# A change to a kernel

A Trainium2 kernel in raw Bass. Each change is traced through the code before it is run; then its result is given, and at the end why.

## The inputs

The reference program's inputs, by name, type and shape:

~~~text
L0_attn_x: float32 [8, 1024, 256]
L0_attn_A: float32 [256, 16, 16]
L0_attn_Bm: float32 [256, 16]
L0_attn_Cm: float32 [256, 16]
L0_attn_Dm: float32 [256]
L0_attn_ln_w: float32 [256]
L0_attn_ln_b: float32 [256]
L0_attn_W_out: float32 [256, 256]
L0_attn_b_out: float32 [256]
L0_ffn_router_weight: float32 [8, 256]
L0_ffn_correction_bias: float32 [8]
L0_ffn_w_gate: float32 [8, 256, 128]
L0_ffn_w_up: float32 [8, 256, 128]
L0_ffn_w_down: float32 [8, 128, 256]
L0_ffn_sw_gate: float32 [256, 128]
L0_ffn_sw_up: float32 [256, 128]
L0_ffn_sw_down: float32 [128, 256]
L1_attn_w_qkv: float32 [768, 256]
L1_attn_w_o: float32 [256, 256]
L1_ffn_wg: float32 [256, 8]
L1_ffn_w1: float32 [8, 256, 1024]
L1_ffn_b1: float32 [8, 1024]
L1_ffn_w2: float32 [8, 1024, 256]
L1_ffn_b2: float32 [8, 256]
~~~

## The kernel

This version passes the check below. Parts that the changes do not touch are left out, as marked.

~~~python
import concourse.bass as bass
from concourse import mybir
from contextlib import ExitStack
class Steps:
    def __init__(self, eng, sem):
        self.eng, self.sem, self.n, self.trip, self.per, self.base, self.first = eng, sem, 0, None, 0, 0, 0
    def mark(self, ins):
        ins.then_inc(self.sem, 1)
        self.n += 1
    def value(self):
        return self.n if self.trip is None else self.trip * self.per + (self.n - self.first * self.per)
    def settle(self):
# ... lines 13 to 21 left out
def bass_ssm_moe_then_attention_moe(
    nc, x_in, A_in, Bm_in, Cm_in, Dm_in, lnw_in, lnb_in, Wout_in, bout_in, rw_in, cb_in, wg_in, wu_in,
    wd_in, swg_in, swu_in, swd_in, wqkv_in, wo_in, wgate_in, w1_in, b1_in, w2_in, b2_in, out,
):
# ... lines 26 to 29 left out
    P = 128
    NB, S, D = x_in.shape
    TB = S // P
    NT = NB * TB
    N = NB * S
    ST = A_in.shape[1]
    CG = P // ST
    NG = D // CG
    DK = D // P
    E, _, I = wg_in.shape
    H = w1_in.shape[2]
    HK = H // P
    EPS = 1e-5
    ROW = D + 3
    Q0 = 2 * NT + E
    CAP = 2 * N // E
    CT = CAP // P
    TRASH = Q0 * P
    BIG = 3e38
    TR = 4
    x_v = x_in.rearrange("b (t p) d -> b p t d", p=P)
    x_h = x_in.rearrange("b (u t p) d -> (b u) p t d", p=P, t=4)
    o_v = out.rearrange("b (t p) d -> b p t d", p=P)
    o_rows = out.rearrange("b s d -> (b s) d")
# ... lines 54 to 59 stand in the diff
    y_h = yexp[0:2 * N, :].rearrange("(h t p k) d -> h p t k d", p=P, t=4, k=2)
    disp1 = disp[0:E * CAP, :].rearrange("(n t p) c -> n p t c", p=P, t=4)
    NBLK = E * CT // 4
    ctx = ExitStack()
    with ctx:
        def sb(name, shape, dt=f32, c=ctx):
            return c.enter_context(nc.sbuf_tensor(name, shape, dt))
        def pb(name, shape, dt=f32, c=ctx):
            return c.enter_context(nc.psum_tensor(name, shape, dt))
        sems = {}
        def sem(name):
            if name not in sems:
                sems[name] = ctx.enter_context(nc.semaphore(name))
            return sems[name]
        ident = sb("ident", [P, P])
        tri = sb("tri", [P, P], bf16)
        ones_b = sb("ones_b", [P, P], bf16)
        mask8 = sb("mask8", [P, CG])
# ... lines 78 to 88 left out
        gates = sb("gates", [P, NT, 2])
        slot_u = sb("slot_u", [P, NT, 2], u32)
        tile_e = sb("tile_e", [1, Q0], i32)
        pad_u = sb("pad_u", [P, E], u32)
        pad_trash = sb("pad_trash", [P, E])
        ef = sb("ef", [P, Q0])
        vq = sb("vq", [P, Q0])
        tq = sb("tq", [P, Q0])
# ... lines 97 to 108 left out
        gt = ub[:, :, 0:NT]
        godd = ub[:, :, NT:2 * NT]
        QT = 32
        GC = 4
        kev = vb[0:CG, :, 0:P]
        cB.close()
        yb = sb("yb", [P, NT, D])
# ... lines 116 to 125 left out
        xn = sb("xn", [P, NT, ROW], f32, cX)
# ... lines 127 to 129 left out
        sgu = sb("sgu", [P, DK, 2 * I], f32, cX)
# ... lines 131 to 136 left out
        q8 = sb("q8", [P, Q0, E], f32, cW)
        cW.close()
        cW = ExitStack()
        wgu = sb("wgu", [P, E * DK, 2 * I], f32, cW)
# ... lines 141 to 147 left out
        bbd = sb("bbd", [P, NG, CG], f32, cS)
        dcg = sb("dcg", [CG, NG], f32, cS)
        cR = ExitStack()
        xt = sb("xt", [P, 4, 2, DK, P], f32, cR)
        cR.close()
        hs = sb("hs", [P, NG, NB, TB], f32, cS)
        lt = sb("lt", [P, 2 * P], f32, cS)
        cQ = ExitStack()
        rt = [sb(f"rt{i}", [P, NT, E], f32, cQ) for i in range(7)]
        mb = sb("mb", [P, NT, E], bf16, cQ)
        r1 = [sb(f"r1_{i}", [P, NT, 2], f32, cQ) for i in range(6)]
        iq = sb("iq", [P, Q0], f32, cQ)
        iq128 = sb("iq128", [P, Q0], f32, cQ)
        trq = sb("trq", [P, Q0], f32, cQ)
        nvq = sb("nvq", [P, Q0], f32, cQ)
        i64 = sb("i64", [P, NT], f32, cQ)
        se = [sb(f"se{i}", [P, E], f32, cQ) for i in range(6)]
        cQ.close()
        th = sb("th", [P, TR, CG, P], f32, cS)
        vst = sb("vst", [P, 2, P], f32, cS)
        hb = sb("hb", [P, 2, CG, NT], f32, cS)
# ... lines 169 to 177 left out
        esg = sb("esg", [P, 2, I], f32, cM)
        eh = sb("eh", [P, 2, I], f32, cM)
        ehT = sb("ehT", [P, 2, P], f32, cM)
        ey = sb("ey", [P, 2, 4, D], f32, cM)
        xr = sb("xr", [P, 4, D], f32, cM)
        sb("zgap", [P, 640], f32, cM)
        zst = sb("zst", [P, 4, 6], f32, cM)
        zmv = sb("zmv", [P, 4, 2], f32, cM)
        zvar = sb("zvar", [P, 2 * NB, 4], f32, cM)
        zrstd = sb("zrstd", [P, 2 * NB, 4], f32, cM)
        zshift = sb("zshift", [P, 2 * NB, 4], f32, cM)
        cM.close()
# ... lines 190 to 196 stand in the diff
        wg1 = sb("wg1", [P, DK, 32], f32, cE)
        sb("egap", [P, 2 * D + P], f32, cE)
        xsum = sb("xsum", [P, DK, NB, TB // 2], f32, cE)
        xtot = sb("xtot", [P, DK], f32, cE)
        vrep = sb("vrep", [P, DK, P], f32, cE)
        attr = sb("attr", [P, D], f32, cE)
        est = sb("est", [P, 4, 6], f32, cE)
        emv = sb("emv", [P, 4, 2], f32, cE)
        evar = sb("evar", [P, 4], f32, cE)
        erstd = sb("erstd", [P, 4], f32, cE)
        enb = sb("enb", [P, 4], f32, cE)
        lt1 = sb("lt1", [P, P], f32, cE)
        lg1 = sb("lg1", [P, NT, E], f32, cE)
        oh1 = sb("oh1", [P, 2, TB, E], f32, cE)
        qa = sb("qa", [P, 2, TB, E], f32, cE)
        keys = sb("keys", [P, 2, TB], f32, cE)
        tops = sb("tops", [P, 2, TB], f32, cE)
        pos = sb("pos", [P, 2, TB], f32, cE)
        fits = sb("fits", [P, 2, TB], f32, cE)
        place = sb("place", [P, 2, TB], f32, cE)
        firsts = sb("firsts", [P, TB], f32, cE)
        sgn = sb("sgn", [P, 2, TB], f32, cE)
        mb1 = sb("mb1", [P, 2, TB, E], bf16, cE)
        carry = sb("carry", [P, 2, E], f32, cE)
        slot1 = sb("slot1", [P, NT, 2], u32, cE)
        ff = sb("ff", [P, 2, NT], f32, cE)
# ... lines 223 to 228 stand in the diff
        cF = ExitStack()
        cP = ExitStack()
        w1h0, w1l0 = (sb(f"w1{x}0", [P, DK, H], f32r, cP) for x in "hl")
        w2h0, w2l0 = (sb(f"w2{x}0", [P, HK, D], f32r, cP) for x in "hl")
        cP.close()
        cP = ExitStack()
        gap1 = sb("gap1", [P, DK * H], f32, cP)
        w1_raw = sb("w1_raw", [P, DK, H], f32, cP)
        gap2 = sb("gap2", [P, HK * D], f32, cP)
        w2_raw = sb("w2_raw", [P, HK, D], f32, cP)
# ... lines 239 to 249 left out
        b1c = sb("b1c", [P, E, HK], f32, cF)
# ... lines 251 to 253 left out
        bank = [pb(f"bank{i}", [P, 512]) for i in range(8)]
# ... lines 255 to 269 left out
        NH2 = TB // 2
# ... lines 271 to 319 left out
        def _(sp):
            sp.dma_start(bcg[0:NG, :], Bm_in.rearrange("(g l) n -> g (l n)", l=CG)).then_inc(sem("state_in"), 16)
            sp.dma_start(bcg[NG:2 * NG, :], Cm_in.rearrange("(g l) n -> g (l n)", l=CG)).then_inc(sem("state_in"), 16)
            sp.dma_start(cb[:, :], cb_in.partition_broadcast(P)).then_inc(sem("cb_in"), 16)
            with nc.allow_non_contiguous_dma(reason="small"):
                def rows_in(b):
                    if b >= 4:
                        sp.wait_ge(sem("xn_done"), 2 * (b - 3))
                    sp.dma_start(xl(b), x_v[b]).then_inc(sem(f"x_in{b % 4}"), 16)
                for b in range(2):
                    rows_in(b)
                sp.wait_ge(sem("zeroed"), 1)
                for k in range(DK):
                    sp.dma_start(rw[:, k, 0:E], rw_in[:, k * P:(k + 1) * P].rearrange("e p -> p e")).then_inc(sem("rw_in"), 16)
# ... lines 334 to 344 stand in the diff
                sp.dma_start(kpad.rearrange("(a p) c -> p a c", p=P), zeros[:, 0:4 * P].rearrange("p (a c) -> p a c", a=2)).then_inc(sem("kpad_rows"), 16)
                sp.wait_ge(sem("kpad_rows"), 16)
                sp.wait_ge(sem("kernels"), 1)
                sp.dma_start(kpad[:, 0:P].rearrange("(g l) j -> l g j", l=CG), kev[:, :, :]).then_inc(sem("kpad_rows"), 16)
                sp.wait_ge(sem("kpad_rows"), 32)
                sp.wait_ge(sem("routed0"), 3)
                for k, wd in ((0, wg_in), (1, wu_in)):
                    sp.dma_start(wgu[:, :, k * I:(k + 1) * I], wd.rearrange("e (k p) i -> p (e k) i", p=P)).then_inc(sem("wgu_in"), 16)
                toep = bass.AP(kpad.tensor, 0, [[CG * 2 * P, NG], [1, P], [2 * P, CG], [1, P]])
# ... lines 354 to 359 left out
                sp.wait_ge(sem("y_ps"), NG)
                sp.wait_ge(sem("rows_stored"), 1)
                disp0 = disp[0:TRASH, :].rearrange("(u a p) c -> u p a c", p=P, a=4)
                for r in range(2):
                    sp.dma_start(er[:, r, :, :], disp0[r]).then_inc(sem(f"er_in{r}"), 16)
                    if r == 0:
                        sp.dma_start(wdn[:, :, :], wd_in.rearrange("e i d -> i e d")).then_inc(sem("wdn_in"), 16)
                sp.wait_ge(sem("wT_ps"), 3)
                for k, wd in ((0, swg_in), (1, swu_in)):
# ... lines 369 to 374 stand in the diff
                        sp.wait_ge(sem("e_idx"), t * 2 + (r - 1))
                        sp.dma_start(er[:, r, :, :], disp0[ds(t * 2 + r, 1)].rearrange("o p a c -> p (o a) c")).then_inc(sem(f"er_in{r}"), 16)
                        if r == 0:
                            sp.sem_inc(sem("xr_out"), 16)
                            sp.wait_ge(sem("xr_out"), t * 32 - 16)
                            sp.dma_start(xr[:, :, :], x_h[ds(t - 1, 1)].rearrange("o p t d -> p (o t) d")).then_inc(sem("xr_in"), 16)
# ... lines 381 to 386 stand in the diff
                def store(b):
                    sp.wait_ge(sem("att_add"), b + 1)
                    sp.dma_start(o_v[b], yb[:, b * TB:(b + 1) * TB, :]).then_inc(sem("residual_out"), 16)
# ... lines 390 to 404 stand in the diff
                for turn in range(2):
                    sp.wait_ge(sem(f"seconds{turn}"), 16 * placed(NU - 1, turn))
                def rows(n, r, first):
                    if not first:
                        sp.wait_ge(sem("fT_ps"), n - 1)
                        sp.wait_ge(sem("f_idx"), n - 1)
                    sp.dma_start(fr[:, r, :, :], disp1[ds(n, 1)].rearrange("o p t c -> p (o t) c")).then_inc(sem(f"fr_in{r}"), 16)
                rows(0, 0, True)
                rows(1, 1, True)
# ... lines 414 to 417 left out
        def _(pool):
            nc.gpsimd.memset(rw[:, :, :], 0.0).then_inc(sem("zeroed"), 1)
            for j, (ap, v) in enumerate(((ident, 0.0), (tri, 1.0), (ones_b, 1.0), (mask8, 1.0), (half_neg, -0.5), (zeros, 0.0))):
# ... lines 421 to 426 left out
            nc.gpsimd.affine_select(out=ident[:, :], in_=ident[:, :], compare_op=ALU.not_equal, fill=1.0, base=0,
# ... lines 428 to 430 left out
            nc.gpsimd.affine_select(out=mask8[:, :], in_=mask8[:, :], compare_op=ALU.is_ge, fill=0.0, base=0,
                                    pattern=[[-ST, CG]], channel_multiplier=1).then_inc(sem("consts"), 1)
            pool.wait_ge(sem("consts"), 3)
            nc.gpsimd.affine_select(out=mask8[:, :], in_=mask8[:, :], compare_op=ALU.is_gt, fill=0.0, base=ST,
                                    pattern=[[ST, CG]], channel_multiplier=-1).then_inc(sem("consts"), 1)
# ... lines 436 to 439 left out
            nc.gpsimd.iota(xn[:, :, D:D + 1], [[2 * P, NT], [0, 1]], base=0, channel_multiplier=2, **io).then_inc(sem("consts"), 1)
            nc.gpsimd.memset(xn[:, :, D + 2:D + 3], 0.0).then_inc(sem("consts"), 1)
            for b in range(NB):
                pool.wait_ge(sem("ln0_var"), b + 1)
                nc.gpsimd.tensor_tensor(rstd[:, b % 4, :], vare[:, b % 4, :], half_neg[:, :], ALU.pow).then_inc(sem("ln0_rstd"), 1)
            pool.wait_ge(sem("sig0"), NB)
            pool.wait_ge(sem("xn_done"), 2 * NB)
            nc.gpsimd.iota(iq[:, :], [[1, Q0]], base=0, channel_multiplier=0, **io).then_inc(sem("iotas"), 1)
            nc.gpsimd.iota(iq128[:, :], [[P, Q0]], base=0, channel_multiplier=0, **io).then_inc(sem("iotas"), 1)
            nc.gpsimd.iota(trq[:, :], [[P, Q0]], base=2 * N, channel_multiplier=1, **io).then_inc(sem("iotas"), 1)
            nc.gpsimd.iota(pad_trash[:, :], [[P, E]], base=TRASH, channel_multiplier=1, **io).then_inc(sem("iotas"), 1)
            nc.gpsimd.iota(i64[:, :], [[P, NT]], base=0, channel_multiplier=0, **io).then_inc(sem("iotas"), 1)
            nc.gpsimd.memset(hs[:, :, :, 0], 0.0).then_inc(sem("states"), 1)
            pool.wait_ge(sem("routed0"), 1)
            pool.wait_ge(sem("xn_done"), 2 * NB)
            pool.wait_ge(sem("filled0"), 16 * (Q0 // 2 - NT))
            for i in range(NT):
                for k in range(2):
                    nc.gpsimd.indirect_dma_start(disp, bass.IndirectOffsetOnAxis(ap=slot_u[:, i, k:k + 1], axis=0),
                                                 xn[:, i, :], None).then_inc(sem("dispatched0"), 16)
            pool.wait_ge(sem("routed0"), 2)
            for e in range(E):
                nc.gpsimd.indirect_dma_start(disp, bass.IndirectOffsetOnAxis(ap=pad_u[:, e:e + 1], axis=0),
                                             zeros[:, 0:ROW], None).then_inc(sem("dispatched0"), 16)
            pool.wait_ge(sem("dispatched0"), 16 * (2 * NT + E))
# ... lines 465 to 477 left out
            with pool.Fori(1, Q0 // 8) as t:
                results_out(t, True)
            for r in range(2):
                pool.wait_ge(sem(f"e_out{r}"), 64 * (Q0 // 8))
# ... lines 482 to 484 left out
            for k in range(2):
                nc.gpsimd.iota(ff[:, k, :], [[P, NT]], base=TRASH + k * N, channel_multiplier=1, **io).then_inc(sem("consts1"), 1)
# ... lines 487 to 493 left out
            def put1(first, last):
                for s_ in range(first, last):
# ... lines 496 to 502 left out
                    if k == 0 and i == t0 == NT // 2:
                        pool.wait_ge(sem("firsts1"), 16 * i)
                        pool.sem_inc(sem("half_dispatched"), 1)
                    nc.gpsimd.indirect_dma_start(disp, bass.IndirectOffsetOnAxis(ap=slot1[:, i, k:k + 1], axis=0),
                                                 xn[:, i, :], None).then_inc(sem(f"seconds{u % 2}" if k else "firsts1"), 16)
# ... lines 508 to 515 left out
            put1(out, 2 * NT)
            def load_w(k, e, r):
                src = (w1_v, w2_v)[k][ds(e, 1)].rearrange("o p k h -> p (o k) h")
# ... lines 519 to 555 left out
            pool.wait_ge(sem("firsts1"), 16 * NT)
# ... lines 557 to 591 left out
        def _(act):
            with nc.allow_non_contiguous_dma(reason="rows of a state matrix"):
                act.dma_start(a_in, A_in.rearrange("(g l) n m -> (l n) g m", l=CG)).then_inc(sem("state_in"), 16)
            act.wait_ge(sem("consts"), 9)
            for c in range(NG // 8):
                act.wait_ge(sem("at_ps"), c + 1)
                nc.scalar.activation(vb[:, 8 * c:8 * c + 8, P:], bank[3 + c % 2][:, :].rearrange("p (g m) -> p g m", g=8), ACT.Copy).then_inc(sem("at_bd"), 1)
            act.wait_ge(sem("bv_ps"), 2)
            nc.scalar.activation(vb[:, :, P - 1:P], bank[7][:, 2 * NG:3 * NG].unsqueeze(2), ACT.Copy).then_inc(sem("at_bd"), 1)
            def norm0(b, h):
                act.wait_ge(sem("ln0_shift"), b + 1)
                for j in range(h * NH2, (h + 1) * NH2):
                    last = nc.scalar.activation(xn[:, b * TB + j, 0:D], xl(b)[:, j, :], ACT.Identity,
                                                bias=shift0[:, b % 4, j:j + 1], scale=rstd[:, b % 4, j:j + 1])
                last.then_inc(sem("xn_done"), 1)
            def store_turn(b, h):
                n = b * NH2 + h
# ... lines 609 to 614 stand in the diff
                if b:
                    act.wait_ge(sem("lx_ps"), b)
                nc.scalar.activation(lt[:, :], bank[2][:, 0:2 * P], ACT.Copy).then_inc(sem("lt"), 1)
            def scores(b):
                act.wait_ge(sem("lx_ps"), b + 1)
                nc.scalar.activation(rt[0][:, b * TB:(b + 1) * TB, :], bank[7][:, 0:2 * P].rearrange("p (t e) -> p t e", t=TB)[:, :, 0:E],
                                     ACT.Sigmoid).then_inc(sem("sig0"), 1)
            def store_chunk(n):
                lv, g, gr = chunks[n]
                m = 1 << lv
                if n == level(LV - 1)[0][0]:
                    act.wait_ge(sem("v_done"), n)
                    nc.scalar.activation(vv[:, :, m:P], vb[:, :, m:P], ACT.Copy).then_inc(sem("v_half"), 1)
                    nc.scalar.activation(vv[:, :, P:P + 1], bc[:, NG:2 * NG].unsqueeze(2), ACT.Copy).then_inc(sem("v_half"), 1)
# ... lines 629 to 631 left out
                if u_on_act(n):
                    pu = bank[3 + 2 * (n % 2)][:, 0:gr * (m + HT)].rearrange("p (g w) -> p g w", g=gr)
                    nc.scalar.activation(ub[:, g:g + gr, P - 2 * m:P - m], pu[:, :, 0:m], ACT.Copy)
                    nc.scalar.activation(ub[:, g:g + gr, P:], pu[:, :, m:], ACT.Copy)
                nc.scalar.activation(to[:, g:g + gr, P - 2 * m:P - m], ps[:, :, 0:m], ACT.Copy)
                nc.scalar.activation(vb[:, g:g + gr, P:], ps[:, :, m:], ACT.Copy).then_inc(sem("v_done"), 1)
# ... lines 638 to 648 left out
            for c in range(NG // 4):
                act.wait_ge(sem("kp_ps"), c + 1)
                nc.scalar.activation(kev[:, 4 * c:4 * c + 4, :], bank[3 + c % 2][0:CG, :].rearrange("p (g j) -> p g j", g=4), ACT.Copy).then_inc(sem("k_out"), 1)
            for c in range(NG // 4):
                act.wait_ge(sem("kp_ps"), NG // 4 + (c + 1))
                nc.scalar.activation(pt[:, 4 * c:4 * c + 4, :], bank[5 + c % 2][:, :].rearrange("p (g j) -> p g j", g=4), ACT.Copy).then_inc(sem("pt"), 1)
            act.wait_ge(sem("state_made"), 1)
            for c in range(NG // GC):
                act.wait_ge(sem("g_ps"), c + 1)
                odd = bank[3 + c % 4][:, :].rearrange("p (g t o) -> p g t o", g=GC, o=2)[:, :, :, 1]
                nc.scalar.activation(godd[:, GC * c:GC * c + GC, :], odd, ACT.Copy, scale=mask2[:, 1:2]).then_inc(sem("g_odd"), 1)
            act.wait_ge(sem("routed0"), 3)
            def copy_v(g, r):
# ... lines 662 to 664 left out
                nc.scalar.activation(vst[:, r:r + 1, :], vv[:, ds(g, 1), 0:P], ACT.Copy).then_inc(sem("vst"), 1)
            def store_y(g, r):
                act.wait_ge(sem("y_ps"), g + 1)
                act.sem_inc(sem("act_passed"), 1)
                nc.scalar.activation(yb[:, :, ds(g * CG, CG)], view(6 + r, "p (l i) -> p i l", l=CG), ACT.Copy).then_inc(sem("y_done"), 1)
# ... lines 670 to 678 left out
            def expert0(q, r, parts=(0, 1, 2)):
                if 0 in parts:
                    act.wait_ge(sem("eT_ps"), q + 1)
                    if not isinstance(q, int) or q >= 2:
                        act.wait_ge(sem("eg_ps"), q - 1)
                    nc.scalar.activation(eT[:, r, :, :], bank[r][:, 0:DK * P].rearrange("p (k m) -> p k m", k=DK), ACT.Copy).then_inc(sem("eT"), 1)
                if 1 in parts and (not isinstance(q, int) or q >= 1):
# ... lines 686 to 688 left out
                    nc.scalar.activation(esg[:, 1 - r, :], bank[3 - r][:, 0:I], ACT.Silu).then_inc(sem("esg"), 1)
                if 2 in parts and (not isinstance(q, int) or q >= 2):
# ... lines 691 to 693 left out
                    nc.scalar.activation(ehT[:, r, :], bank[4 + r][:, 0:P], ACT.Copy).then_inc(sem("ehT"), 1)
            def z_norm(n, a):
# ... lines 696 to 700 left out
                if a == 3:
                    last.then_inc(sem("z_rows"), 1)
            for q in range(16):
                expert0(q, q % 2)
            with act.Fori(2, Q0 // 8) as t:
                for a in range(8):
                    expert0(t * 8 + a, a % 2)
                    if 2 <= a < 6:
                        z_norm(t - 2, a - 2)
            expert0(Q0, Q0 % 2, (1, 2))
            expert0(Q0 + 1, (Q0 + 1) % 2, (2,))
            for a in range(4):
                z_norm(2 * NB - 1, a)
            def end_norm(n):
                act.wait_ge(sem("x1_shift"), n + 1)
                for a in range(4):
# ... lines 717 to 728 stand in the diff
                    act.wait_ge(sem("o_ps"), n)
                for k in range(DK):
                    nc.scalar.activation(gT4[:, k, :].rearrange("p (a m) -> p a m", a=4), view(k, "p (a m) -> p a m", a=4)[:, :, ::-1], ACT.Gelu,
                                         bias=cols[:, 2 + k:3 + k], scale=cols[:, k:k + 1]).then_inc(sem("gT4"), 1)
            def end_silu(n):
                act.wait_ge(sem("gu4_ps"), n + 1)
                if n:
                    act.wait_ge(sem("hT4"), n)
                nc.scalar.activation(sl4[:, :], bank[2][:, :], ACT.Silu).then_inc(sem("sl4"), 1)
            def end_nT(n, j):
# ... lines 739 to 741 left out
                for k in range(DK):
                    nc.scalar.activation(nT[:, j, k, :], bank[6][:, k * 2 * P:(k + 1) * 2 * P], ACT.Copy,
                                         accum_out=xsum[:, k, n // 2, 2 * (n % 2) + j:2 * (n % 2) + j + 1]).then_inc(sem("nT"), 1)
            def end_lt(n):
# ... lines 746 to 748 left out
                nc.scalar.activation(lt1[:, :], bank[7][:, 0:P], ACT.Copy).then_inc(sem("lt1"), 1)
            def end_lg(n):
                act.wait_ge(sem("lx1_ps"), n + 1)
                nc.scalar.activation(lg1[:, 4 * n:4 * n + 4, :], bank[7][:, 3 * P:4 * P].rearrange("p (t e) -> p t e", t=4)[:, :, 0:E],
                                     ACT.Copy).then_inc(sem("lg1"), 1)
            def end_vrep(b):
                act.wait_ge(sem("xtot"), b + 1)
                if b:
                    act.wait_ge(sem("att_ps"), b)
                nc.scalar.activation(vrep[:, :, :], xtot[:, :].unsqueeze(2).broadcast_to([P, DK, P]), ACT.Copy).then_inc(sem("vrep"), 1)
            def end_attr(b):
                act.wait_ge(sem("att_ps"), b + 1)
# ... lines 761 to 776 stand in the diff
                    end_nT(n - 1, 0)
                if n % 2 and b >= 0:
                    end_attr(b)
                if n:
                    end_nT(n - 1, 1)
                if more:
                    end_gelu(n + 1)
                if n:
                    end_lt(n - 1)
                if more:
                    end_silu(n + 1)
                if n:
                    end_lg(n - 1)
                end_norm(n)
            for j in range(2):
                end_nT(2 * NB - 1, j)
            end_lt(2 * NB - 1)
            end_lg(2 * NB - 1)
# ... lines 795 to 804 stand in the diff
                act.wait_ge(sem("h_ps"), n * HK)
                for k in range(DK):
                    nc.scalar.activation(fTh[:, k, :], bank[k][:, :], ACT.Copy).then_inc(sem("fTh"), 1)
            def gate(n, par):
                act.wait_ge(sem("garg"), n + 1)
                nc.scalar.activation(grow[:, par, :], garg[:, :], ACT.Sigmoid, scale=2.0).then_inc(sem("grow"), 1)
            def hidden(e, n, j):
                m = n * HK + j
                act.wait_ge(sem("h_ps"), m + 1)
                act.wait_ge(sem("h_lo"), m + 1)
                act.sem_inc(sem("act_passed"), 1)
                nc.scalar.activation(hf[:, j % 2, :], bank[2 + j % 2][:, :], ACT.Relu, bias=b1c[:, ds(e, 1), j]).then_inc(sem("hf"), 1)
            act.wait_ge(sem("fT_ps"), 1)
            for k in range(DK):
                nc.scalar.activation(fTh[:, k, :], bank[k][:, :], ACT.Copy).then_inc(sem("fTh"), 1)
# ... lines 820 to 833 left out
        def _(pe):
            pe.wait_ge(sem("consts"), 9)
            def turn(b, h):
                n = b * NH2 + h
                if n >= 2:
                    pe.wait_ge(sem(f"xt_ready{h % 2}"), n // 2)
                pe.wait_ge(sem("xn_done"), 2 * b + h // 2 + 1)
                for a in range(2):
                    for c in range(DK):
                        last = nc.tensor.transpose(bank[h % 2][:, (a * DK + c) * P:(a * DK + c + 1) * P],
                                                   xn[:, b * TB + 2 * h + a, c * P:(c + 1) * P], ident[:, :])
                last.then_inc(sem("tp_ready"), 1)
            def logit(b, h):
                for r in range(2):
                    pe.wait_ge(sem(f"xt_ready{r}"), 2 * b + h + 1)
# ... lines 849 to 852 left out
                for c in range(DK):
                    for j in range(4):
                        last = nc.tensor.matmul(bank[2][j * QT:(j + 1) * QT, h * P:(h + 1) * P], rw[:, c, :],
                                                xt[:, (b * NH2 + 2 * h + j // 2) % 4, j % 2, c, :], start=(c == 0), stop=(c == DK - 1),
                                                tile_position=(0, j * QT), skip_group_check=True)
                last.then_inc(sem("xt_used"), 1)
            def cross(b):
# ... lines 860 to 862 left out
                for h in range(2):
                    last = nc.tensor.transpose(bank[7][:, h * P:(h + 1) * P], lt[:, h * P:(h + 1) * P], ident[:, :])
# ... lines 865 to 882 left out
            nc.tensor.transpose(bank[7][:, 0:2 * NG], bcg[:, :], ident[0:2 * NG, 0:2 * NG]).then_inc(sem("bv_ps"), 1)
            pe.wait_ge(sem("state_made"), 2)
            for c in range(NG // 8):
                if c >= 2:
                    pe.wait_ge(sem("at_bd"), c - 1)
                for g in range(8):
                    for r in halves:
                        last = nc.tensor.matmul(bank[3 + c % 2][r, g * HT:(g + 1) * HT], ub[r, 8 * c + g, P:], ident[r, r], start=True, stop=True,
# ... lines 891 to 915 left out
            for c in range(NG // 4):
                if c >= 2:
                    pe.wait_ge(sem("k_out"), c - 1)
                for g in range(4):
                    gg = 4 * c + g
                    last = nc.tensor.matmul(bank[3 + c % 2][0:CG, g * P:(g + 1) * P], bbd[:, gg, :], vv[:, gg, 1:P + 1], start=True, stop=True)
                last.then_inc(sem("kp_ps"), 1)
            for c in range(NG // 4):
                if c >= 2:
                    pe.wait_ge(sem("pt"), c - 1)
                for g in range(4):
                    last = nc.tensor.transpose(bank[5 + c % 2][:, g * P:(g + 1) * P], ub[:, 4 * c + g, 0:P], ident[:, :])
# ... lines 928 to 931 left out
            for c in range(NG // GC):
                if c >= 4:
                    pe.wait_ge(sem("gt"), c - 3)
                for g in range(GC * c, GC * c + GC):
                    for q in range(P // QT):
                        o = (g - GC * c) * 2 * NT
                        last = nc.tensor.matmul(bank[3 + c % 4][q * QT:(q + 1) * QT, o:o + 2 * NT].rearrange("p (t o) -> p t o", o=2),
                                                pt[:, g, q * QT:(q + 1) * QT], xn[:, :, g * CG + 2 * q:g * CG + 2 * q + 2],
# ... lines 940 to 943 left out
                pe.wait_ge(sem("states"), c + 1)
# ... lines 945 to 949 left out
            def out_pair(u, h2):
                t = u * 2 + h2
                for r in range(2):
# ... lines 953 to 959 left out
                    for l in range(CG):
                        last = nc.tensor.matmul(bank[6 + r][:, l * NT:(l + 1) * NT], th[:, 2 * h2 + r, l, :],
                                                xn[:, :, ds(t * 2 * CG + (r * CG + l), 1)].rearrange("p i o -> p (i o)"),
                                                start=False, stop=(l == CG - 1), skip_group_check=True)
# ... lines 964 to 970 left out
            for j in (2, 0):
                for kd in range(DK):
                    for ko in range(DK):
                        last = nc.tensor.transpose(bank[j][:, kd * D + ko * P:kd * D + (ko + 1) * P],
                                                   raws[j][:, ko, kd * P:(kd + 1) * P], ident[:, :])
# ... lines 976 to 992 left out
            def turn0(q, a, w):
# ... lines 994 to 998 left out
                for k in range(DK):
                    last = nc.tensor.transpose(bank[r][:, k * P:(k + 1) * P], er[:, a // 4, a % 4, k * P:(k + 1) * P], ident[:, :])
                last.then_inc(sem("eT_ps"), 1)
            def up0(q, r, e):
# ... lines 1003 to 1005 left out
                for k in range(DK):
                    w = wgu[:, :, :].rearrange("p (e k) i -> p e (k i)", k=DK)[:, ds(e, 1), k * 2 * I:(k + 1) * 2 * I]
                    last = nc.tensor.matmul(bank[2 + r][:, 0:2 * I], eT[:, r, k, :], w.rearrange("p o i -> p (o i)"),
                                            start=(k == 0), stop=(k == DK - 1))
                last.then_inc(sem("eg_ps"), 1)
            def back0(q, r):
# ... lines 1012 to 1014 left out
                nc.tensor.transpose(bank[4 + r][:, 0:P], eh[:, r, :], ident[:, :]).then_inc(sem("ehT_ps"), 1)
# ... lines 1016 to 1045 left out
            with pe.Fori(1, Q0 // 8 - 1) as t:
                eight(t)
            eight(Q0 // 8 - 1, last=True)
            regs, read_expert, expert_of = expert_registers("last_expert")
            for a in (-3, -2, -1):
                read_expert(Q0 // 8, a)
            up0(Q0 - 1, 1, expert_of(-1))
            back0(Q0 - 2, 0)
            down0(Q0 - 3, 1, expert_of(-3))
            back0(Q0 - 1, 1)
            down0(Q0 - 2, 0, expert_of(-2))
# ... lines 1057 to 1078 stand in the diff
                if n % 2 == 0 and b >= 0:
# ... lines 1080 to 1086 stand in the diff
            def end_out(n):
                pe.wait_ge(sem("gT4"), n * 2 + 2)
                if n:
                    pe.wait_ge(sem("x1_sum"), n)
                for a in range(4):
                    for k in range(DK):
                        nc.tensor.matmul(out_bank(a), gT4[:, k, a * P:(a + 1) * P], woT[:, k, :], start=(k == 0 and a % 2 == 0), stop=False, skip_group_check=True)
            def end_shared(n):
                pe.wait_ge(sem("hT4"), n + 1)
                for a in range(4):
                    last = nc.tensor.matmul(out_bank(a), hT4[:, a * P:(a + 1) * P], sdn[:, :], start=False, stop=True, skip_group_check=True)
                last.then_inc(sem("o_ps"), 1)
            def end_rows(n, j):
# ... lines 1100 to 1102 left out
                for k in range(DK):
                    for a in range(2):
                        last = nc.tensor.transpose(bank[6][:, (2 * k + a) * P:(2 * k + a + 1) * P], xn[:, 4 * n + 2 * j + a, k * P:(k + 1) * P], ident[:, :])
# ... lines 1106 to 1119 left out
            def end_lx(n):
                pe.wait_ge(sem("lt1"), n + 1)
                nc.tensor.transpose(bank[7][:, 3 * P:4 * P], lt1[:, :], ident[:, :]).then_inc(sem("lx1_ps"), 1)
            def end_ranks(u):
                nt = units[u][1]
                pe.wait_ge(sem("mb1"), u + 1)
                rk = bank[7][:, 0:2 * (nt + 1) * E].rearrange("p (k t e) -> p k t e", k=2, e=E)
                nc.tensor.matmul(rk[:, :, 0:nt, :], tri[:, :], mb1[:, :, 0:nt, :], start=True, stop=False, skip_group_check=True)
                for d in range(1, nt + 1):
                    last = nc.tensor.matmul(rk[:, :, d:nt + 1, :], ones_b[:, :], mb1[:, :, 0:nt + 1 - d, :], start=False, stop=(d == nt), skip_group_check=True)
                last.then_inc(sem("rk_ps"), 1)
            def end_att(b):
                pe.wait_ge(sem("vrep"), b + 1)
                for k in range(DK):
                    last = nc.tensor.matmul(bank[3][:, 0:D], vrep[:, k, :], wM[:, k, :], start=(k == 0), stop=(k == DK - 1))
# ... lines 1135 to 1149 stand in the diff
                    end_rows(n - 1, 0)
                end_shared(n)
                if n % 2 and b >= 0:
                    pe.wait_ge(sem("hT4"), n + 1)
                    end_att(b)
                if n:
                    end_rows(n - 1, 1)
                if more:
                    end_zT(n + 1)
                if n:
                    end_logits(n - 1)
                if more:
# ... lines 1162 to 1172 left out
            def turn2(n, r, w):
                pe.wait_ge(sem(f"fr_in{r}"), w)
                pe.wait_ge(sem("fTl"), n * 2 + 2)
                for k in range(DK):
                    for a in range(4):
                        last = nc.tensor.transpose(bank[k][:, a * P:(a + 1) * P], fr[:, r, a, k * P:(k + 1) * P], ident[:, :])
# ... lines 1179 to 1219 left out
        def _(dve):
# ... lines 1221 to 1235 left out
            fb = [P, NG, CG]
# ... lines 1237 to 1268 left out
            def bce(ap):
                return ap.unsqueeze(1).broadcast_to([P, NT, E])
            def bct(ap):
                return ap.unsqueeze(2).broadcast_to([P, NT, E])
# ... lines 1273 to 1284 left out
            def routing():
# ... lines 1286 to 1290 left out
                pair = sc[:, :, :].rearrange("p t (g h k) -> p (t g) h k", g=2, h=H2)
                hi = t2[:, :, :].rearrange("p t (g h k) -> p (t g) h k", g=2, h=H2)
                c.mark(v.tensor_tensor(hi[:, :, :, 0], pair[:, :, :, 0], pair[:, :, :, 1], ALU.max))
                c.run(v.tensor_tensor(hi[:, :, :, 1], pair[:, :, :, 0], pair[:, :, :, 1], ALU.min))
# ... lines 1295 to 1309 left out
                c.run(v.tensor_tensor(t3[:, :, :].rearrange("p t (g k) -> p (t g) k", g=2), sc[:, :, :].rearrange("p t (g k) -> p (t g) k", g=2),
                                      e_[:, :, :].rearrange(fl).unsqueeze(2).broadcast_to([P, 2 * NT, G2]), ALU.mult))
# ... lines 1312 to 1318 left out
                c.run(v.tensor_scalar(xn[:, :, D + 1], key, -1.0, float(E), ALU.mult, ALU.add))
# ... lines 1320 to 1338 left out
                c.run(v.tensor_copy(cnt[:, :], flat(run).rearrange(et, e=E)[:, :, NT - 1]))
# ... lines 1340 to 1343 left out
                c.run(v.tensor_tensor(flat(tot).rearrange(et, e=E), cnt[:, :].unsqueeze(2).broadcast_to([P, E, NT]),
                                      i64[:, :].unsqueeze(1).broadcast_to([P, E, NT]), ALU.is_gt))
# ... lines 1346 to 1394 left out
                qe = [P, Q0, E]
# ... lines 1396 to 1413 left out
                c.run(v.tensor_scalar(vq[:, :], nvq[:, :], part[:, 0:1], None, ALU.is_gt))
                yield
                c.run(v.tensor_tensor(tq[:, :], vq[:, :], trq[:, :], ALU.mult))
                yield
                c.run(v.tensor_tensor(tq[:, :], trq[:, :], tq[:, :], ALU.subtract))
                yield
                dve.sem_inc(sem("routed0"), 1)
            def store_turn(b, h):
                n = b * NH2 + h
# ... lines 1423 to 1428 stand in the diff
                if what == "chunk":
                    if not u_on_act(i):
                        store_chunk(i)
                elif what == "turn" and h % 2:
                    store_turn(i, h)
                elif what == "slots":
                    while not placed:
                        next(steps)
                elif what == "stats":
                    ln_stats(i)
                elif what == "shift":
                    ln_shift(i)
                elif what == "route":
                    for _ in range(i):
                        next(steps, None)
                elif what == "ranks":
                    while not chosen:
                        next(steps)
# ... lines 1447 to 1453 stand in the diff
                even = bank[3 + c % 4][:, :].rearrange("p (g t o) -> p g t o", g=GC, o=2)[:, :, :, 0]
                v.scalar_tensor_tensor(out=gt[:, GC * c:GC * c + GC, :], in0=even, scalar=mask2[:, 0:1], in1=godd[:, GC * c:GC * c + GC, :],
                                       op0=ALU.mult, op1=ALU.add).then_inc(sem("gt"), 1)
            gbt = gt.rearrange("p g (b t) -> p g b t", b=NB)
            dve.wait_ge(sem("gt"), NG // GC)
            dve.wait_ge(sem("states"), 1)
            v.tensor_copy(hs[:, :, :, 1], gbt[:, :, :, 0]).then_inc(sem("states"), 1)
            for c in range(1, TB - 1):
                dve.wait_ge(sem("step_ps"), c)
                v.tensor_tensor(hs[:, :, :, c + 1], bank[5][:, 0:NG * NB].rearrange("p (g b) -> p g b", g=NG), gbt[:, :, :, c], ALU.add).then_inc(sem("states"), 1)
            dve.wait_ge(sem("states"), TB)
            def spread(t):
                for r in range(2):
                    if not isinstance(t, int):
                        dve.wait_ge(sem("y_ps"), t * 2 + (r - 1))
                    sh = [P, CG, NT]
# ... lines 1470 to 1478 left out
            def numbers(u, r, t):
                z.run(v.tensor_tensor(idx[:, :], er[:, r, :, D + 1], ef[:, ds(u * 4, 4)], ALU.is_equal))
                z.run(v.tensor_tensor(idx[:, :], idx[:, :], er[:, r, :, D], ALU.add))
                dve.sem_inc(sem("e_idx"), 1)
# ... lines 1483 to 1485 left out
            def expert0(q, a, t, parts=(0, 1)):
                loop = not isinstance(q, int)
                r = a % 2
                if 0 in parts:
# ... lines 1490 to 1492 left out
                    v.tensor_tensor(eh[:, r, :], bank[2 + r][:, I:2 * I], esg[:, r, :], ALU.mult).then_inc(sem("eh"), 1)
# ... lines 1494 to 1503 left out
            def z_norm(n, a):
                i = ds(n, 1)
                if a == 0:
                    dve.wait_ge(sem("xr_in"), n * 16 + 16)
                    z.run(v.tensor_tensor(xr[:, :, :], xr[:, :, :], xn[:, ds(n * 4, 4), 0:D], ALU.add))
# ... lines 1509 to 1528 left out
            with dve.Fori(1, Q0 // 8) as t:
# ... lines 1530 to 1533 left out
            z.leave(Q0 // 8 - 1)
            for a in range(2):
                expert0(Q0 + a, a, Q0 // 8, (1,))
# ... lines 1537 to 1592 left out
            def end_choose(u):
# ... lines 1594 to 1602 left out
                y.mark(v.tensor_tensor(xn[:, tiles, D + 2], tops[:, 1, 0:nt], tops[:, 0, 0:nt], ALU.subtract))
                y.run(v.tensor_scalar(xn[:, tiles, D + 1], keys[:, 1, 0:nt], -1.0, float(E), ALU.mult, ALU.add))
# ... lines 1605 to 1625 left out
            dve.wait_ge(sem("ey"), Q0)
# ... lines 1627 to 1632 left out
            for n in range(2 * NB):
                more = n + 1 < 2 * NB
# ... lines 1635 to 1641 left out
                if more:
                    end_experts(n + 1, 0)
                shift(n)
                if more and n % 2 and b >= 0:
                    end_attention(b)
                if more:
# ... lines 1648 to 1666 left out
            for k, (hi, lo, raw) in enumerate(((w1h0, w1l0, w1_raw), (w2h0, w2l0, w2_raw))):
# ... lines 1668 to 1735 left out
def kernel(**inputs):
# ... lines 1737 to 1742 left out
    for name in _INS:
        a = _np.ascontiguousarray(inputs[name])
        arrays[f"in_{name}_dram"] = a
        args.append(nc.dram_tensor(f"in_{name}_dram", a.shape, _mybir.dt.from_np(a.dtype), kind="ExternalInput").ap())
    for i, (shape, dtype) in enumerate(_OUTS):
        dt = _mybir.dt.from_np(_np.dtype(dtype))
        args.append(nc.dram_tensor(f"out_{i}_dram", shape, dt, kind="ExternalOutput").ap())
# ... lines 1750 to 1752 left out
~~~

## The check

Each version is built for the chip and then run in the instruction-level simulator with its race detector on. The run must end, and the outputs must be finite and agree with the reference within bounds. A version can fail by a data race, a semaphore race, a deadlock, NaN or inf, wrong values, a read of memory that it has not written, or a refusal by the build. The simulator fills memory that was never written with NaN and refuses most reads of bytes that still belong to an earlier tile.

## Change 1, to the kernel above

~~~diff
--- before.py
+++ after.py
@@ -54,6 +54,7 @@
     w1_v = w1_in.rearrange("e (k p) h -> e p k h", p=P)
     w2_v = w2_in.rearrange("e (k p) d -> e p k d", p=P)
     xres = nc.dram_tensor("x_and_norm", [2 * NB, P, 4, D], f32).ap()
+    xts = nc.dram_tensor("turned_rows", [NT // 2, P, 2, DK, P], f32).ap()
     kpad = nc.dram_tensor("conv_kernels", [D, 2 * P], f32).ap()
     disp = nc.dram_tensor("dispatched", [TRASH + 2 * N, ROW], f32).ap()
     yexp = nc.dram_tensor("expert_rows", [2 * N + Q0 * P, D], f32).ap()
@@ -190,7 +191,7 @@
         cE = ExitStack()
         xg = sb("xg", [P, 2, 4, D], f32, cE)
         pair = sb("pair", [P, 2, DK, 4 * P], f32, cE)
-        xT4, gT4 = pair[:, 0, :, :], pair[:, 1, :, :]
+        gT4 = pair[:, 1, :, :]
         sl4 = sb("sl4", [P, 4 * P], f32, cE)
         hT4 = sb("hT4", [P, 4 * P], f32, cE)
         nT = sb("nT", [P, 2, DK, 2 * P], f32, cE)
@@ -223,6 +224,8 @@
         kf = sb("kf", [P, 2, NT], f32, cE)
         t128 = sb("t128", [P, E, CT], f32, cE)
         c8 = sb("c8", [P, E], f32, cE)
+        sb("xgap", [P, 416], f32, cE)
+        xT4 = (sb("xT4", [P, 4, DK, P], f32, cE), pair[:, 0, :, :].rearrange("p k m -> p (k m)").rearrange("p (a k m) -> p a k m", a=4, k=DK))
         cE.close()
         cE1.close()
         cX.close()
@@ -334,11 +337,19 @@
                 for j, v in enumerate((lnw_in, lnb_in)):
                     sp.dma_start(cols[:, 2 * j:2 * j + 2], v.rearrange("(k p) -> p k", p=P)).then_inc(sem("cols_in"), 16)
                 fill = zeros[:, :].rearrange("p (a c) -> p a c", a=2)
+                def turned_out(b):
+                    for n in range(b * NH2, (b + 1) * NH2):
+                        sp.wait_ge(sem(f"xt_ready{n % 2}"), n // 2 + 1)
+                        sp.dma_start(xts[n], xt[:, n % 4, :, :, :]).then_inc(sem(f"turned{n % 4}"), 16)
                 for b in range(2, NB):
                     rows_in(b)
-                sp.dma_start(dcg[:, :], Dm_in.rearrange("(g l) -> l g", l=CG)).then_inc(sem("dcg_in"), 16)
+                    if b >= 4:
+                        turned_out(b - 4)
+                sp.dma_start(dcg[:, :], Dm_in.rearrange("(g l) -> l g", l=CG)).then_inc(sem("cols_in"), 16)
                 for raw, w in zip(raws, (Wout_in, wqkv_in[2 * D:3 * D, :], wo_in)):
                     sp.dma_start(raw[:, :, :], w.rearrange("(k p) d -> p k d", p=P)).then_inc(sem("wraw_in"), 16)
+                for b in range(NB - 4, NB):
+                    turned_out(b)
                 sp.wait_ge(sem("zeroed"), 2)
                 for j in range(NT, Q0 // 2):
                     sp.dma_start(disp_fill[:, 2 * j:2 * j + 2, :], fill).then_inc(sem("filled0"), 16)
@@ -369,6 +380,12 @@
                     sp.dma_start(sgu[:, :, k * I:(k + 1) * I], wd.rearrange("(k p) i -> p k i", p=P)).then_inc(sem("shared_in"), 16)
                 sp.dma_start(sdn[:, :], swd_in).then_inc(sem("shared_in"), 16)
                 sp.dma_start(bo[:, :], bout_in.partition_broadcast(P)).then_inc(sem("shared_in"), 16)
+                def turned_in(n):
+                    sp.dma_start(xT4[n % 2][:, :, :, :].rearrange("p (h a) k m -> p h (a k m)", h=2),
+                                 xts[2 * n:2 * n + 2].rearrange("h p a k m -> p h (a k m)")).then_inc(sem(f"turned{n % 2}"), 16)
+                for j in range(4):
+                    sp.wait_ge(sem(f"turned{j}"), 16 * (NT // 8))
+                turned_in(0)
                 with sp.Fori(1, Q0 // 8) as t:
                     for r in range(2):
                         sp.wait_ge(sem("eT_ps"), t * 8 + (4 * r - 4))
@@ -381,6 +398,9 @@
                     sp.wait_ge(sem("xr_sum"), t)
                     sp.dma_start(xres[ds(t - 1, 1)].rearrange("o p t d -> p (o t) d"), xr[:, :, :]).then_inc(sem("xr_out"), 16)
                 sp.wait_ge(sem("xr_out"), 2 * 16 * 2 * NB)
+                sp.wait_ge(sem("eT_ps"), Q0)
+                sp.wait_ge(sem("e_idx"), Q0 // 4)
+                turned_in(1)
                 sp.wait_ge(sem("rows_stored"), 2)
                 sp.wait_ge(sem("consts1"), 1)
                 sp.dma_start(wg1[:, :, 0:E], wgate_in.rearrange("(k p) e -> p k e", p=P)).then_inc(sem("wg1_in"), 16)
@@ -390,15 +410,17 @@
                 for n in range(2 * NB):
                     if n >= 2:
                         sp.wait_ge(sem("x1_sum"), n - 1)
+                        sp.wait_ge(sem("gu4_ps"), n - 1)
+                        turned_in(n)
                     sp.dma_start(xg[:, n % 2, :, :], xres[n]).then_inc(sem(f"xg_in{n % 2}"), 16)
                     sp.dma_start(yl[:, n % 2, :, :, :], y_h[n]).then_inc(sem(f"yl_in{n % 2}"), 16)
                     if n >= 6 and n % 2 == 0:
                         store((n - 6) // 2)
                     if n == 13:
                         sp.wait_ge(sem("half_dispatched"), 1)
-                        sp.dma_start(w1_raw[:, :, :], w1_v[0]).then_inc(sem("w1_first"), 16)
-                        sp.dma_start(w2_raw[:, :, :], w2_v[0]).then_inc(sem("w2_first"), 16)
-                        sp.dma_start(b1c[:, :, :], b1_in.rearrange("e (k p) -> p e k", p=P)).then_inc(sem("b1_in"), 16)
+                        sp.dma_start(w1_raw[:, :, :], w1_v[0]).then_inc(sem("first_in"), 16)
+                        sp.dma_start(w2_raw[:, :, :], w2_v[0]).then_inc(sem("first_in"), 16)
+                        sp.dma_start(b1c[:, :, :], b1_in.rearrange("e (k p) -> p e k", p=P)).then_inc(sem("first_in"), 16)
                 for b in range(NB - 3, NB):
                     store(b)
                 sp.wait_ge(sem("firsts1"), 16 * NT)
@@ -609,6 +631,7 @@
                 act.wait_ge(sem("tp_ready"), n + 1)
                 if n >= 4:
                     act.wait_ge(sem("xt_used"), n // 2 - 1)
+                    act.wait_ge(sem(f"turned{n % 4}"), 16 * (n // 4))
                 nc.scalar.activation(xt[:, n % 4, :, :, :], view(0, "p (a c m) -> p a c m", a=2, c=DK), ACT.Copy).then_inc(sem("xt_ready0"), 1)
             def store_logits(b):
                 act.wait_ge(sem("xt_used"), 2 * b + 2)
@@ -717,12 +740,6 @@
                     last = nc.scalar.activation(xn[:, n * 4 + a, 0:D], yb[:, n * 4 + a, :], ACT.Identity, bias=enb[:, a:a + 1], scale=erstd[:, a:a + 1])
                     if a % 2:
                         last.then_inc(sem("n1"), 1)
-            def end_xT(n):
-                act.wait_ge(sem("xT_ps"), n + 1)
-                if n:
-                    act.wait_ge(sem("gu4_ps"), n)
-                for k in range(DK):
-                    nc.scalar.activation(xT4[:, k, :], bank[k][:, :], ACT.Copy).then_inc(sem("xT4"), 1)
             def end_gelu(n):
                 act.wait_ge(sem("zT_ps"), n + 1)
                 if n:
@@ -761,16 +778,13 @@
                 if b:
                     act.wait_ge(sem("att_add"), b)
                 nc.scalar.activation(attr[:, :], bank[3][:, 0:D], ACT.Copy).then_inc(sem("attr"), 1)
-            act.wait_ge(sem("cols_in"), 32)
+            act.wait_ge(sem("cols_in"), 48)
             act.wait_ge(sem("ey_ps"), Q0)
-            end_xT(0)
             end_gelu(0)
             end_silu(0)
             for n in range(2 * NB):
                 more = n + 1 < 2 * NB
                 b = (n - 3) // 2
-                if more:
-                    end_xT(n + 1)
                 if n % 2 and b >= 0:
                     end_vrep(b)
                 if n:
@@ -795,10 +809,10 @@
             end_vrep(NB - 1)
             end_attr(NB - 1)
             for hi, raw, k in ((w1h0, w1_raw, 1), (w2h0, w2_raw, 2)):
-                act.wait_ge(sem(f"w{k}_first"), 16)
+                act.wait_ge(sem("first_in"), 48)
                 nc.scalar.activation(hi[:, :, :], raw[:, :, :], ACT.Copy).then_inc(sem("w_high"), 1)
             act.sem_inc(sem("hf"), 2)
-            act.wait_ge(sem("b1_in"), 16)
+            act.wait_ge(sem("first_in"), 48)
             nc.scalar.activation(warm[:, :], part[:, :], ACT.Sigmoid)
             def high(n):
                 act.wait_ge(sem("fT_ps"), n + 1)
@@ -1057,22 +1071,16 @@
             down0(Q0 - 1, 1, expert_of(-1))
             for reg in regs:
                 pe.free_register(reg)
-            def end_xT(n):
+            def end_zT(n):
+                pe.wait_ge(sem("z_rows"), n + 1)
                 if n:
                     pe.wait_ge(sem("gT4"), n * 2)
-                for k in range(DK):
-                    for a in range(4):
-                        last = nc.tensor.transpose(bank[k][:, a * P:(a + 1) * P], xn[:, n * 4 + a, k * P:(k + 1) * P], ident[:, :])
-                last.then_inc(sem("xT_ps"), 1)
-            def end_zT(n):
-                pe.wait_ge(sem("z_rows"), n + 1)
-                pe.wait_ge(sem("xT4"), n * 2 + 2)
                 for k in range(DK):
                     for a in range(4):
                         last = nc.tensor.transpose(bank[k][:, a * P:(a + 1) * P], yb[:, n * 4 + a, k * P:(k + 1) * P], ident[:, :])
                 last.then_inc(sem("zT_ps"), 1)
             def end_gu(n):
-                pe.wait_ge(sem("xT4"), n * 2 + 2)
+                pe.wait_ge(sem(f"turned{n % 2}"), 16 * (NT // 8 + n // 2 + 1))
                 if n:
                     pe.wait_ge(sem("hT4"), n)
                 b = (n - 4) // 2
@@ -1080,7 +1088,7 @@
                     pe.wait_ge(sem("attr"), b + 1)
                 for j in range(2):
                     for k in range(DK):
-                        last = nc.tensor.matmul(bank[2 + j][:, :], sgu[:, k, j * I:(j + 1) * I], xT4[:, k, :], start=(k == 0), stop=(k == DK - 1))
+                        last = nc.tensor.matmul(bank[2 + j][:, :].rearrange("p (a m) -> p a m", a=4), sgu[:, k, j * I:(j + 1) * I], xT4[n % 2][:, :, k, :], start=(k == 0), stop=(k == DK - 1))
                 last.then_inc(sem("gu4_ps"), 1)
             def out_bank(a):
                 return bank[4 + a // 2][:, (a % 2) * D:(a % 2 + 1) * D]
@@ -1135,15 +1143,12 @@
                 last.then_inc(sem("att_ps"), 1)
             pe.wait_ge(sem("shared_in"), 64)
             pe.wait_ge(sem("ey"), Q0)
-            end_xT(0)
             end_zT(0)
             end_gu(0)
             for n in range(2 * NB):
                 more = n + 1 < 2 * NB
                 b = (n - 3) // 2
                 end_out(n)
-                if more:
-                    end_xT(n + 1)
                 for u in ending(n - 2):
                     end_ranks(u)
                 if n:
@@ -1423,6 +1428,7 @@
                 dve.wait_ge(sem("tp_ready"), n + 1)
                 if n >= 4:
                     dve.wait_ge(sem("xt_used"), n // 2 - 1)
+                    dve.wait_ge(sem(f"turned{n % 4}"), 16 * (n // 4))
                 v.tensor_copy(xt[:, n % 4, :, :, :], view(1, "p (a c m) -> p a c m", a=2, c=DK)).then_inc(sem("xt_ready1"), 1)
             steps = routing()
             for what, i, h in plan:
@@ -1447,7 +1453,7 @@
             for _ in steps:
                 pass
             dve.wait_ge(sem("k_out"), NG // 4)
-            dve.wait_ge(sem("dcg_in"), 16)
+            dve.wait_ge(sem("cols_in"), 48)
             v.tensor_tensor(kev[:, :, P - 1], kev[:, :, P - 1], dcg[:, :], ALU.add).then_inc(sem("kernels"), 1)
             for c in range(NG // GC):
                 dve.wait_ge(sem("g_odd"), c + 1)
~~~

### Trace

1. Hunks in order.
 - New DRAM tensor `xts`.
 - `xT4` loses its name in `pair`; `gT4` stays.
 - `xgap` is added. `xT4` becomes two buffers, a new tile and `pair[:, 0]`.
 - SP: `turned_out` stores `xt` slots to `xts` on `turned0..3`. `dcg` moves to `cols_in`.
 - SP: `turned_in` is defined, the four semaphores are awaited, and `turned_in(0)` precedes the expert loop.
 - SP: `turned_in(1)` follows the loop, and `turned_in(n)` runs in the end loop. The first weights and `b1c` share `first_in`.
 - ACT: `store_turn` waits on `turned`, `end_xT` is removed, and the waits become 48.
 - PE: `end_xT` is removed, `end_zT` waits on `gT4`, and `end_gu` reads `xT4[n % 2]`.
 - DVE: `store_turn` waits on `turned`, and the `dcg` wait becomes `cols_in` 48.

2. Sizes. `out_bank` places two D-wide blocks in one 512-column bank, so D = 256 and DK = 2. `bank[7]` holds 2P = 256 columns, the transposed `lt`, read as `t=TB` blocks of QT = 32, so TB = 8 and NH2 = 4. `view(6 + r, "p (l i) -> p i l", l=CG)` over 512 columns gives CG * NT = 512. The end loop uses four tiles for each of 2 * NB trips, so NT = 8 * NB. With NT = 64, NB = 8, CG = 8 and NG = 32. The trip `n == 13` exists and `view` fills its bank, so these agree. There are 32 turns, n = 0..31.

3. Semaphore counts on `turned`. Each of the four gets 32 / 4 = 8 stores, 128 in all, equal to `16 * (NT // 8)`. Turn 4 reuses slot 0 and waits for `turned0` at 16, which is store 0. Turn 17 waits for `turned1` at 64, stores 1, 5, 9 and 13. Turn 31 waits for `turned3` at 112, the seven stores before its own. Can two stores on one semaphore overlap, so that a partial count misleads? Store n waits for `xt_ready{n % 2}` at n // 2 + 1, and that copy itself waited for store n - 4 in full. No overlap, so the counts are sound.

4. Semaphore counts on the loads. SP waits for all four at 128 before `turned_in(0)`. Load 0 brings `turned0` to 144, and PE waits for 16 * (8 + 0 + 1) = 144. Load 1 brings `turned1` to 144. Load 2 follows `gu4_ps` at 1, hence after the PE had seen load 0. Load 15 makes `turned1` 128 + 8 * 16 = 256, and PE waits for 16 * (8 + 7 + 1) = 256. Reuse of a buffer at trip n is gated by `gu4_ps >= n - 1`, so `end_gu(n - 2)` has read it. This pairing closes.

5. Does `turned_out` stall SP in a cycle? At b = 4, `rows_in(4)` waits for `xn_done` 2, then stores 0..3 wait for turns 0..3. Those need batch 0 normalised, and its rows were loaded long before. Turns 4..7 need stores 0..3, which are issued once turns 0..3 are copied. For batch 7 the stores follow `dcg` and `raws`, whose printed lines contain no wait. The exact `plan` is left out, but the loads run about four batches ahead of the stores. No cycle shows.

6. Merged semaphores. `cols_in` receives two `cols` loads and `dcg`, 48 in all; both printed waiters ask for 48. `first_in` receives three DMAs, and all printed waits ask for 48. The Trainium skill, on DMA, warns that only a full count shows landing when DMAs share a semaphore; 48 is the full count here. Closed.

7. Removed `end_xT`. It used banks 0 and 1 between gelu and the next `zT`. `end_zT(n)` now waits for `gT4` at 2n, which is the gelu read of the previous trip over both k. At n = 0, `ey` at Q0 precedes it. The bank reuse is ordered.

8. Layout of the new operand. `xt[:, slot, a, c, m]` holds the transposed tiles 2n + a. Loading turns 2n and 2n + 1 gives four tiles as `(h a)`, the same 4n + a the old transpose read from `xn`. The matmul moving operand `xT4[n % 2][:, :, k, :]` has shape [128, 4, 128] against a bank viewed as 4 by 128. It is float32 in SBUF with dim 0 as partitions, so it is legal and the values match.

9. Where do the bytes of `xt` live, now that a DMA reads them later than PE did? `xt` is entered in `cR`, then `cR.close()`, and the next line is `hs = sb("hs", [P, NG, NB, TB], f32, cS)`. `xt` is 4 * 2 * 2 * 128 * 4 = 8192 bytes a partition. `hs` is 32 * 64 * 4 = 8192 bytes. On a stack of contexts `hs` takes the bytes just released, exactly those of `xt`.

10. First writer of `hs`: Pool, `nc.gpsimd.memset(hs[:, :, :, 0], 0.0)`. It writes one word in eight over the full 8192 bytes, so it hits all four slots. The waits before it are `sig0` at NB and `xn_done` at 2 * NB, then five iotas. In the earlier code `sig0` at 8 implied that every logit matmul had read `xt`, since `scores(7)` follows `lx_ps` 8, which follows the copy of `lt` after `xt_used` 16.

11. New readers: stores 28..31 of `turned_out(7)`, reading slots 0..3. Is their completion ordered before the memset? `store_turn` waits cover only stores up to 27, because no turn 32 exists. The wait on the last stores is SP's own `sp.wait_ge(sem(f"turned{j}"), 16 * (NT // 8))`, far later, before the expert loop. Pool gains no wait on `turned` in any hunk, and the printed Pool lines from the `ln0_rstd` loop to the memset are contiguous.

12. Could some other chain order them? `filled0` comes from DMAs issued behind the stores, but Pool waits for it only after the memset, and the Trainium skill on DMA states that completion is not FIFO per issuing engine. `sig0` descends from PE and ACT, which never wait for stores 28..31. SP may even be delayed while Pool proceeds. So a DMA read of `xt` and a Pool write of `hs` on the same bytes are unordered.

13. Remaining places. `turned_in(1)` writes `pair[:, 0]` after `eT_ps` Q0 and `e_idx` Q0 // 4, a deliberate cover of `er`. The address of the new `xT4[0]` behind `xgap` rests on left-out allocations, so its neighbours during the expert loop cannot be fixed from the printed lines.

14. Weighing. Counts, shapes, banks and turn order hold. The fault met first is the unordered pair in steps 9 to 12, stores 28..31 against the `hs` memset. In practice the stores may usually land in time, which would keep values right, but the detector needs an ordering and none exists. The forecast is a data race on SBUF.

Verdict before the run: it fails with a data race (chance of passing: 10 in 100).

### Result

The version failed with a data race.

~~~text
RaceCondition: Single-core race (core 0)
WRITE(hs) without proper synchronization with prior op READ(xt) that updates turned0 to 128, but this WRITE only waited on turned0 >= 112. The prior op is SDMA packets on HWDGE queue of SP (qSPDynamicHW) engines 0,1,2,3,4,5,6,7,8,9,10,11,12,13,14,15 (#47 on engine 0).
Prior Instruction I-133 :  SP DMACopy wait:S[xt_ready0]>=15 out=[dt.float32@turned_rows_set+1835008:[[512, 128], [1, 512]]] in=[dt.float32@xt_set:[[2048, 128], [1, 512]]] queue=qSPDynamicHW mode=Copy oob_is_err=True cce_op=AluOpType.bypass single_packet=False ant_dge_precooked=True  update:S[turned0]+=16
Current Instruction I-441 :  PL Memset out=[dt.float32@hs_set:[[2048, 128], [8, 256]]] mode=Const constant=0  update:S[states]++1
~~~

## Trying a fix

Steps 9 to 12 found it: I-133 is store 28 (`xt_ready0` 15), taking `turned0` to 128; Pool's I-441 is covered only to 112. Stores 29 to 31 stand alike. `turned_out` brought it. The strided memset touches every slot, so here Pool is to wait for all four counts.

~~~diff
--- before.py
+++ after.py
@@ -472,4 +472,6 @@
             nc.gpsimd.iota(pad_trash[:, :], [[P, E]], base=TRASH, channel_multiplier=1, **io).then_inc(sem("iotas"), 1)
             nc.gpsimd.iota(i64[:, :], [[P, NT]], base=0, channel_multiplier=0, **io).then_inc(sem("iotas"), 1)
+            for j in range(4):
+                pool.wait_ge(sem(f"turned{j}"), 16 * (NT // 8))
             nc.gpsimd.memset(hs[:, :, :, 0], 0.0).then_inc(sem("states"), 1)
             pool.wait_ge(sem("routed0"), 1)
~~~

Each semaphore reaches 128 after its eighth store, so the memset follows every read of `xt`; the DVE writes of `hs` follow through `states`. `turned_in` increments only after SP has waited for the same counts, so Pool's wait stays sound. The last stores show no wait on the memset, so no cycle appears. The remaining risk is a hidden second fault at the new `xT4` or `pair` addresses, which rest on left-out lines. A pass is likely. Chance of passing: 84 in 100.

The patched version passed the check.

The run confirms that the four waits close the race and that no second fault hid behind it in the check; the patched version was not run on a chip. The four waits cover all four slots, and the memset writes in every slot. It gives up the overlap of the memset with the last four stores. The rest of the change stays.

## Why change 1 failed

A later tile may be written over a tile's bytes only after the last reader of those bytes of the earlier tile has finished. For a DMA reader, the Trainium skill on DMA makes the completion semaphore, at its full count, the ordering an author has.

Before the change only PE is seen to read `xt`, and `sig0` at NB ordered those reads before the memset. A chip could be harmed too: a late store could put zeros into `turned_rows`, which later feeds `end_gu`. No run shown tells how often that would happen.

The trace in hindsight. The forecast was right, and by the true cause. Steps 9 to 11 decided it: the shared bytes, the memset over all four slots, and stores 28 to 31 left uncovered. The memset pattern of 256 elements confirms NG * NB = 256 from step 2.

One statement in step 12 is false: that PE and ACT "never wait for stores 28..31". PE does wait, in `end_gu`, for `turned0` and `turned1` at 144, which lies past 128. That wait comes long after `sig0`, so the finding stands.

Steps 5 and 13 rested on left-out lines, the `plan` and the addresses behind `xgap`. The patched version keeps both as they were, so for the check those doubts are settled.

To carry over. When a DMA becomes a new reader of a tile whose bytes a later tile reuses, find the first writers of those bytes in the later tile and check that each is ordered, by its own wait or through a chain of waits, after the last round of DMAs; slot-reuse waits cover only the rounds before it.
